# A change to a kernel

A Trainium2 kernel in Tile. Each change is traced through the code before it is run; then its result is given, and at the end why.

## The inputs

From the reference program:

~~~python
kernel_name = 'mk_prb_d1_jaxref_r8_c0c512'
~~~

The reference program's inputs, by name, type and shape:

~~~text
L0_attn_hidden_states: float32 [2, 512, 512]
L0_attn_qkv_w: float32 [12288, 512]
L0_attn_out_w: float32 [512, 4096]
L0_attn_gate_w: float32 [4096, 512]
L0_attn_norm_w: float32 [4096]
L0_ffn_W_base: float32 [512, 512]
L0_ffn_b_base: float32 [512]
L0_ffn_W_router: float32 [8, 512]
L0_ffn_A: float32 [8, 16, 512]
L0_ffn_B: float32 [8, 512, 16]
~~~

## The kernel

This version passes the check below.

~~~python
from contextlib import ExitStack
import numpy as np
import concourse.bass as bass
import concourse.tile as tile
from concourse import mybir
from concourse._compat import with_exitstack
from concourse.masks import make_identity
F32 = mybir.dt.float32
AF = mybir.ActivationFunctionType
ALU = mybir.AluOpType
AX = mybir.AxisListType
PSUM = bass.MemoryType.PSUM
DRAM = bass.MemoryType.DRAM
P = 128
B, S, HID = 2, 512, 512
H, D = 32, 128
KC = HID // P
TB = S // P
NT = B * TB
HG = 4
NG = H // HG
NP = H // 2
NE, R = 8, 16
ER = NE * R
SCALING = 32 / R
EPS = 1e-5
LOWEST = -3.0e38
SLOPE = (1 / 2 ** (8 / H)) ** (np.arange(H) + 1.0) * (1.0 - 1 / (32 - 1 + 1e-5) + 1e-5)
BLOCK_DECAY = [float(x) for x in np.exp(-SLOPE * P).astype(np.float32)]
@with_exitstack
def attn_moe_kernel(ctx: ExitStack, tc: tile.TileContext, x, qk_w, v_w, gate_w, out_w, norm_w,
                    decay, base_w, base_b, router_a_w, lora_b, out):
    nc = tc.nc
    def pool(name, space=None, bufs=1):
        kw = {"space": space} if space is not None else {}
        return ctx.enter_context(tc.tile_pool(name=name, bufs=bufs, **kw))
    keep = pool("keep")
    dram = pool("dram", DRAM)
    gated_pool = pool("gated_pool")
    wts = pool("wts")
    ps = pool("ps", PSUM)
    banks = {"ch": 4, "sc": 2, "at": 2}
    def bank(tag):
        return ps.tile([P, 512], F32, tag=tag, name=f"ps_{tag}", bufs=banks[tag])
    def mm(o, lhsT, rhs, start, stop):
        nc.tensor.matmul(o, lhsT, rhs, start=start, stop=stop)
    ssq = [keep.tile([P, S], F32, tag=f"ssq{b}", name=f"ssq{b}") for b in range(B)]
    ident = keep.tile([P, P], F32, tag="ident", name="ident")
    ones = keep.tile([P, 1], F32, tag="ones", name="ones")
    nw = keep.tile([P, H], F32, tag="nw", name="nw")
    xnT = [wts.tile([P, KC, S], F32, tag=f"xnT{b}", name=f"xnT{b}") for b in range(B)]
    xsum = [wts.tile([P, 2, S], F32, tag=f"xsum{i}", name=f"xsum{i}") for i in range(4)]
    g_kept = [dram.tile([P, 2, 2, B, S // 2], F32, tag=f"g_kept{p}", name=f"g_kept{p}") for p in range(NP)]
    x_kept = dram.tile([P, NT, HID], F32, tag="x_kept", name="x_kept")
    def inv_sqrt(sp, mean_sq, n, name, scale=None):
        a = sp.tile([P, n], F32, tag=f"{name}a", name=f"{name}a")
        y = sp.tile([P, n], F32, tag=f"{name}y", name=f"{name}y")
        z = sp.tile([P, n], F32, tag=f"{name}z", name=f"{name}z")
        if scale is None:
            nc.vector.tensor_scalar_add(a, mean_sq, EPS)
        else:
            nc.vector.tensor_scalar(a, mean_sq, scale, EPS, ALU.mult, ALU.add)
        nc.scalar.activation(z, a, AF.Sqrt)
        nc.vector.reciprocal(y, z)
        nc.vector.tensor_tensor(z, y, y, ALU.mult)
        nc.vector.tensor_tensor(z, z, a, ALU.mult)
        nc.vector.tensor_scalar(z, z, -0.5, 1.5, ALU.mult, ALU.add)
        nc.vector.tensor_tensor(y, y, z, ALU.mult)
        return y
    units, masks = {}, {}
    def load_unit(name):
        kind, i = name
        w = wts.tile([P, 2, KC, P], F32, tag="w", name="w", bufs=6)
        if kind == "qk":
            nc.sync.dma_start(w, qk_w[i])
        elif kind == "g":
            for j in range(2):
                nc.sync.dma_start(w[:, j], gate_w[2 * i + j])
        else:
            for j in range(2):
                g, h = divmod(2 * i + j, HG)
                nc.sync.dma_start(w[:, j], v_w[g][:, :, h * D : (h + 1) * D])
        s = wts.tile([P, 4, 2, P], F32, tag="ws", name="ws", bufs=3)
        a11, a12, a21, a22 = w[:, 0, 0:2], w[:, 0, 2:4], w[:, 1, 0:2], w[:, 1, 2:4]
        nc.gpsimd.tensor_tensor(s[:, 0], a21, a22, ALU.add)
        nc.gpsimd.tensor_tensor(s[:, 1], s[:, 0], a11, ALU.subtract)
        nc.gpsimd.tensor_tensor(s[:, 2], a11, a21, ALU.subtract)
        nc.gpsimd.tensor_tensor(s[:, 3], a12, s[:, 1], ALU.subtract)
        units[name] = w, s
    def unit_names(p):
        return [("qk", 2 * p), ("v", p), ("g", p), ("qk", 2 * p + 1)] if p < NP else []
    def load_pair(p):
        if p >= NP:
            return
        for j in range(2):
            m = wts.tile([P, 2, P], F32, tag="mask", name="mask", bufs=4)
            nc.sync.dma_start(m[:, 0, :], decay[2 * p + j][:, :P])
            nc.sync.dma_start(m[:, 1, :], decay[2 * p + j][P - 1, P : 2 * P].partition_broadcast(P))
            masks[2 * p + j] = m
    with tc.tile_pool(name="setup", bufs=1) as sp:
        x_sb = [sp.tile([P, HID], F32, tag=f"x{t}", name=f"x{t}") for t in range(NT)]
        make_identity(nc, ident)
        nc.gpsimd.memset(ones, 1.0)
        wra = sp.tile([P, KC, NE + ER], F32, tag="wra", name="wra")
        wbase = sp.tile([P, KC, HID], F32, tag="wbase", name="wbase")
        wlb = sp.tile([P, HID], F32, tag="wlb", name="wlb")
        bias = sp.tile([P, HID], F32, tag="bias", name="bias")
        for t in range(NT):
            nc.sync.dma_start(x_sb[t], x[t * P : (t + 1) * P, :])
            if t == 2:
                nc.sync.dma_start(wra, router_a_w)
        nc.sync.dma_start(wbase, base_w)
        nc.sync.dma_start(bias, base_b.partition_broadcast(P))
        nc.sync.dma_start(wlb, lora_b)
        for name in unit_names(0):
            load_unit(name)
        nc.sync.dma_start(nw, norm_w)
        nc.gpsimd.tensor_scalar(nw, nw, 0.5, None, ALU.mult)
        load_pair(0)
        def base(t):
            b, tt = divmod(t, TB)
            bp = bank("ch")
            for c in range(KC):
                mm(bp, xnT[b][:, c, tt * P : (tt + 1) * P], wbase[:, c, :], c == 0, c == KC - 1)
            nc.vector.tensor_tensor(x_sb[t], x_sb[t], bp, ALU.add)
        lg = sp.tile([P, NT, NE], F32, tag="lg", name="lg")
        hl = sp.tile([P, NT, NE, R], F32, tag="hl", name="hl")
        stats = sp.tile([P, NT, 6], F32, tag="stats", name="stats")
        mv = sp.tile([P, NT, 2], F32, tag="mv", name="mv")
        for g, ts in enumerate(((0,), (1, 2), (3, 4, 5), (6, 7))):
            for t in ts:
                nc.vector.bn_stats(stats[:, t, :], x_sb[t])
                nc.vector.bn_aggr(mv[:, t, :], stats[:, t, :])
            rstd = inv_sqrt(sp, mv[:, ts[0] : ts[-1] + 1, 1], len(ts), f"ln{g}")
            for i, t in enumerate(ts):
                b, tt = divmod(t, TB)
                xn = sp.tile([P, HID], F32, tag="xn", name="xn", bufs=4)
                nc.vector.tensor_scalar(xn, x_sb[t], mv[:, t, 0:1], rstd[:, i : i + 1],
                                        ALU.subtract, ALU.mult)
                tp = bank("ch")
                for c in range(KC):
                    nc.tensor.transpose(tp[:, c * P : (c + 1) * P], xn[:, c * P : (c + 1) * P], ident)
                nc.scalar.copy(xnT[b][:, :, tt * P : (tt + 1) * P],
                               tp.rearrange("p (c s) -> p c s", c=KC))
                ra = bank("sc")
                for c in range(KC):
                    mm(ra[:, : NE + ER], xnT[b][:, c, tt * P : (tt + 1) * P], wra[:, c, :],
                       c == 0, c == KC - 1)
                nc.scalar.copy(lg[:, t, :], ra[:, :NE])
                nc.scalar.copy(hl[:, t].rearrange("p e r -> p (e r)"), ra[:, NE : NE + ER])
                if t > 2:
                    base(t - 3)
        for t in range(NT - 3, NT):
            base(t)
        prio = sp.tile([P, NT, NE], F32, tag="prio", name="prio")
        for e in range(NE):
            nc.gpsimd.memset(prio[:, :, e : e + 1], float(NE - e))
        def small(name, shape):
            return sp.tile(shape, F32, tag=name, name=name)
        def wide(v):
            return v.unsqueeze(2).to_broadcast([P, NT, NE])
        def largest(lg_, n):
            m, c, hit = small(f"m{n}", [P, NT]), small(f"c{n}", [P, NT]), small(f"hit{n}", [P, NT, NE])
            nc.vector.tensor_reduce(m, lg_, AX.X, ALU.max)
            nc.vector.tensor_tensor(hit, lg_, wide(m), ALU.is_equal)
            nc.vector.tensor_tensor(hit, hit, prio, ALU.mult)
            nc.vector.tensor_reduce(c, hit, AX.X, ALU.max)
            nc.vector.tensor_tensor(hit, hit, wide(c), ALU.is_equal)
            return m, hit
        m1, hit1 = largest(lg, 1)
        lg2 = small("lg2", [P, NT, NE])
        nc.vector.scalar_tensor_tensor(lg2, hit1, LOWEST, lg, ALU.mult, ALU.add)
        m2, hit2 = largest(lg2, 2)
        e2, w1, w2 = (small(n, [P, NT]) for n in ("e2", "w1", "w2"))
        nc.vector.tensor_tensor(e2, m2, m1, ALU.subtract)
        nc.scalar.activation(e2, e2, AF.Exp)
        nc.vector.tensor_scalar_add(w1, e2, 1.0)
        nc.vector.reciprocal(w1, w1)
        nc.vector.tensor_scalar_mul(w1, w1, SCALING)
        nc.vector.tensor_tensor(w2, w1, e2, ALU.mult)
        nc.vector.tensor_tensor(hit1, hit1, wide(w1), ALU.mult)
        nc.vector.tensor_tensor(hit2, hit2, wide(w2), ALU.mult)
        nc.vector.tensor_tensor(hit1, hit1, hit2, ALU.add)
        nc.vector.tensor_tensor(hl.rearrange("p t e r -> p (t e) r"),
                                hl.rearrange("p t e r -> p (t e) r"),
                                hit1.rearrange("p t e -> p (t e)").unsqueeze(2).to_broadcast([P, NT * NE, R]),
                                ALU.mult)
        b11, b12, b21, b22 = xnT[0][:, 0:2], xnT[1][:, 0:2], xnT[0][:, 2:4], xnT[1][:, 2:4]
        nc.vector.tensor_tensor(xsum[0], b12, b11, ALU.subtract)
        nc.vector.tensor_tensor(xsum[1], b22, xsum[0], ALU.subtract)
        nc.vector.tensor_tensor(xsum[2], b22, b12, ALU.subtract)
        nc.vector.tensor_tensor(xsum[3], b21, xsum[1], ALU.subtract)
        for t in range(NT):
            nc.gpsimd.tensor_tensor(x_sb[t], x_sb[t], bias, ALU.add)
        for q in range(NT // 4):
            tp = bank("ch")
            for i in range(4):
                nc.tensor.transpose(tp[:, i * P : (i + 1) * P],
                                    hl[:, q * 4 + i].rearrange("p e r -> p (e r)"), ident)
            hT = sp.tile([P, 4 * P], F32, tag="hT", name="hT", bufs=2)
            nc.scalar.copy(hT, tp)
            for i in range(4):
                t = q * 4 + i
                lp = bank("ch")
                mm(lp, hT[:, i * P : (i + 1) * P], wlb, True, True)
                nc.vector.tensor_tensor(x_sb[t], x_sb[t], lp, ALU.add)
                nc.sync.dma_start(x_kept[:, t, :], x_sb[t])
    first_phase = ctx.enter_context(ExitStack())
    work = first_phase.enter_context(tc.tile_pool(name="work", bufs=1))
    qT, kT, v_sb, gate = {}, {}, {}, {}
    rms = {}
    def tmp(tag, bufs):
        return work.tile([P, S], F32, tag=tag, name=tag, bufs=bufs)
    def product(o, a, b, first, flip):
        def step(o_, lhsT, rhs, start, stop):
            nc.tensor.matmul(o_, lhsT, rhs, start=start, stop=stop, skip_group_check=True)
        if not flip:
            for c in range(2):
                step(o, a[:, c, :], b[:, c, :], first and c == 0, c == 1)
            return
        for i in range(TB):
            for c in range(2):
                step(o[:, i * P : (i + 1) * P], b[:, c, i * P : (i + 1) * P], a[:, c, :],
                     first and i == 0 and c == 0, c == 1)
    def unit(name):
        kind, n = name
        w, s = units.pop(name)
        t1, t2, t3, t4 = xsum
        flip = kind == "v"
        def done(f, b, c):
            if kind == "qk":
                to, tag = ((qT, "q"), (kT, "k"))[f]
                to[n, b] = tmp(tag, 6)
                nc.scalar.activation(to[n, b], c, AF.Silu)
            elif kind == "v":
                v_sb[2 * n + f, b] = tmp("v", 8)
                nc.scalar.activation(v_sb[2 * n + f, b], c, AF.Silu)
            else:
                gate[2 * n + f, b] = tmp("gate", 6)
                nc.scalar.activation(gate[2 * n + f, b], c, AF.Tanh, scale=0.5)
        def add(tag, bufs, p, t):
            o = tmp(tag, bufs)
            nc.vector.tensor_tensor(o, p, t, ALU.add)
            return o
        b11, b12, b21, b22 = xnT[0][:, 0:2], xnT[1][:, 0:2], xnT[0][:, 2:4], xnT[1][:, 2:4]
        pa = bank("ch")
        product(pa, w[:, 0, 0:2], b11, True, flip)
        p1 = tmp("p1", 1)
        nc.scalar.copy(p1, pa)
        yield
        pb = bank("ch")
        product(pb, s[:, 1], t2, True, flip)
        u2 = add("u2", 2, pb, p1)
        yield
        pc = bank("ch")
        product(pc, s[:, 0], t1, True, flip)
        u4 = add("u4", 1, pc, u2)
        yield
        pd = bank("ch")
        product(pd, s[:, 2], t3, True, flip)
        done(1, 1, add("c", 3, pd, u4))
        yield
        product(pa, w[:, 0, 2:4], b21, False, flip)
        done(0, 0, pa)
        yield
        product(pc, s[:, 3], b22, False, flip)
        done(0, 1, add("c", 3, pc, u2))
        yield
        product(pd, w[:, 1, 2:4], t4, False, flip)
        done(1, 0, add("c", 3, pd, u2))
        yield
    def attend(head, b):
        q, k, v = qT.pop((head, b)), kT.pop((head, b)), v_sb.pop((head, b))
        mask = masks[head]
        pk = bank("sc")
        for j in range(TB - 1):
            nc.tensor.transpose(pk[:, j * P : (j + 1) * P], k[:, j * P : (j + 1) * P], ident)
        kd = work.tile([P, TB - 1, P], F32, tag="kd", name="kd", bufs=2)
        nc.scalar.activation(kd.rearrange("p j d -> p (j d)"), pk[:, : (TB - 1) * P], AF.Copy,
                             scale=mask[:, 0, P - 1 : P])
        pc = bank("sc")
        for j in range(TB):
            mm(pc[:, j * P : (j + 1) * P], k[:, j * P : (j + 1) * P], q[:, j * P : (j + 1) * P], True, True)
        sc = work.tile([P, TB, P], F32, tag="scores", name="scores", bufs=2)
        nc.vector.tensor_tensor(sc, pc.rearrange("p (j n) -> p j n", j=TB),
                                mask[:, 0, :].unsqueeze(1).to_broadcast([P, TB, P]), ALU.mult)
        qd = work.tile([P, TB - 1, P], F32, tag="qd", name="qd", bufs=2)
        nc.gpsimd.tensor_tensor(qd, q[:, P:].rearrange("p (j n) -> p j n", j=TB - 1),
                                mask[:, 1, :].unsqueeze(1).to_broadcast([P, TB - 1, P]), ALU.mult)
        yield
        pu = bank("sc")
        for j in range(TB - 1):
            mm(pu[:, j * P : (j + 1) * P], kd[:, j, :], v[:, j * P : (j + 1) * P], True, True)
        state = work.tile([P, TB - 1, D], F32, tag="state", name="state", bufs=2)
        nc.vector.tensor_copy(state[:, 0, :], pu[:, :P])
        for j in range(1, TB - 1):
            nc.vector.scalar_tensor_tensor(state[:, j, :], state[:, j - 1, :], BLOCK_DECAY[head],
                                           pu[:, j * P : (j + 1) * P], ALU.mult, ALU.add)
        yield
        pa = bank("at")
        for j in range(TB):
            o = pa[:, j * P : (j + 1) * P]
            mm(o, v[:, j * P : (j + 1) * P], sc[:, j, :], True, j == 0)
            if j:
                mm(o, state[:, j - 1, :], qd[:, j - 1, :], False, True)
        if head == 0:
            nc.scalar.activation(ssq[b], pa, AF.Square)
        else:
            sq = tmp("sq", 2)
            nc.scalar.activation(sq, pa, AF.Square)
            nc.gpsimd.tensor_tensor(ssq[b], ssq[b], sq, ALU.add)
        gT = tmp("gT", 3)
        nc.vector.scalar_tensor_tensor(gT, gate.pop((head, b)), 1.0, pa, ALU.add, ALU.mult)
        nc.sync.dma_start(g_kept[head // 2][:, :, head % 2, b, :], gT.rearrange("p (f s) -> p f s", f=2))
        yield
    def projections(p):
        after = unit_names(p + 1)
        for i, name in enumerate(unit_names(p)):
            for j, _ in enumerate(unit(name)):
                if j == 0 and after:
                    load_unit(after[i])
                yield
    for _ in projections(0):
        pass
    HT, HO = S // 2, HID // 2
    w_o, gated, gsum, wsum = {}, {}, {}, {}
    FIRST, LAST = (1, 6, 5, 7), (2, 3, 4)
    def load_out_w(p, where, tag, bufs=None):
        g, h = divmod(2 * p, HG)
        w = where.tile([P, 2, HID], F32, tag=tag, name="wo", bufs=bufs)
        nc.sync.dma_start(w, out_w[g][:, h : h + 2, :])
        for j in range(2):
            nc.scalar.activation(w[:, j, :], w[:, j, :], AF.Copy, scale=nw[:, 2 * p + j : 2 * p + j + 1])
        w_o[p] = w
    def load_gated(f, p):
        gated[f, p] = gated_pool.tile([P, 2, B, HT], F32, tag="gated", name="gated", bufs=4)
        nc.sync.dma_start(gated[f, p], g_kept[p][:, f])
    def operands(f, p):
        a = gated[f, p]
        s = gsum[f, p] = gated_pool.tile([P, 4, HT], F32, tag="gsum", name="gsum", bufs=3)
        nc.vector.tensor_tensor(s[:, 0], a[:, 0, 1], a[:, 1, 1], ALU.add)
        nc.vector.tensor_tensor(s[:, 1], s[:, 0], a[:, 0, 0], ALU.subtract)
        nc.vector.tensor_tensor(s[:, 2], a[:, 0, 0], a[:, 0, 1], ALU.subtract)
        nc.vector.tensor_tensor(s[:, 3], a[:, 1, 0], s[:, 1], ALU.subtract)
        w = w_o[p]
        b11, b12, b21, b22 = w[:, 0, :HO], w[:, 0, HO:], w[:, 1, :HO], w[:, 1, HO:]
        t = wsum[f, p] = wts.tile([P, 4, HO], F32, tag="ws", name="wsum", bufs=3)
        nc.gpsimd.tensor_tensor(t[:, 0], b12, b11, ALU.subtract)
        nc.gpsimd.tensor_tensor(t[:, 1], b22, t[:, 0], ALU.subtract)
        nc.gpsimd.tensor_tensor(t[:, 2], b22, b12, ALU.subtract)
        nc.gpsimd.tensor_tensor(t[:, 3], b21, t[:, 1], ALU.subtract)
    def out_product(f, p, n, sums):
        a, s, w, t = gated[f, p], gsum[f, p], w_o[p], wsum[f, p]
        l, r = {1: (a[:, 0, 0], w[:, 0, :HO]), 2: (a[:, 1, 0], w[:, 1, :HO]), 3: (s[:, 3], w[:, 1, HO:]),
                4: (a[:, 1, 1], t[:, 3]), 5: (s[:, 0], t[:, 0]), 6: (s[:, 1], t[:, 1]),
                7: (s[:, 2], t[:, 2])}[n]
        for i in range(2):
            nc.tensor.matmul(sums[n][:, i * HO : (i + 1) * HO], l[:, i * P : (i + 1) * P], r,
                             start=p == 0 and i == 0, stop=p == NP - 1, skip_group_check=True)
    EARLY = 3
    sums = [{}, {}]
    for p in range(NP):
        load_pair(p + 1)
        mine = projections(p + 1)
        if p == NP - 2:
            for i in range(2):
                load_out_w(i, wts, "w", 6)
            for i in range(EARLY):
                load_gated(0, i)
        if p == NP - 1:
            for i in range(2, 6):
                load_out_w(i, wts, "w", 6)
            for n in FIRST:
                sums[0][n] = bank("ch")
            for i in range(EARLY):
                operands(0, i)
            early = iter([(i, n) for i in range(EARLY) for n in FIRST])
        gap = 0
        for head, b in ((2 * p, 0), (2 * p + 1, 0), (2 * p, 1), (2 * p + 1, 1)):
            for _ in attend(head, b):
                for _ in range(2 + (gap % 3 == 0)):
                    next(mine, None)
                if p == NP - 1:
                    out_product(0, *next(early), sums[0])
                gap += 1
        for _ in mine:
            pass
    first_phase.close()
    late = pool("late")
    pr = bank("at")
    sums[0][2], sums[0][3], sums[0][4] = bank("sc"), bank("sc"), bank("at")
    load_gated(0, EARLY)
    for i in range(EARLY):
        for n in LAST:
            out_product(0, i, n, sums[0])
        if i == 0:
            rms = []
            for b in range(B):
                for tt in range(TB):
                    mm(pr[:, b * TB + tt : b * TB + tt + 1], ssq[b][:, tt * P : (tt + 1) * P], ones, True, True)
            rms = inv_sqrt(late, pr[:, : B * TB], B * TB, "rms", 1.0 / (H * D))
    x_back = late.tile([P, NT, HID], F32, tag="x_back", name="x_back")
    todo = [(0, p) for p in range(EARLY, NP)] + [(1, p) for p in range(NP)]
    HELD = 3
    def finish(f, n, b, half, u, v):
        y = late.tile([P, 2, HO], F32, tag=f"y{n}", name=f"y{n}")
        for i in range(2):
            t = b * TB + 2 * f + i
            nc.vector.scalar_tensor_tensor(y[:, i], u[:, i * HO : (i + 1) * HO], rms[:, t : t + 1],
                                           x_back[:, t, half * HO : (half + 1) * HO], ALU.mult, ALU.add)
        for i in range(2):
            t = b * TB + 2 * f + i
            nc.vector.scalar_tensor_tensor(y[:, i], v[:, i * HO : (i + 1) * HO], rms[:, t : t + 1],
                                           y[:, i], ALU.mult, ALU.add)
            nc.sync.dma_start(out[t * P : (t + 1) * P, half * HO : (half + 1) * HO], y[:, i])
    def whole(n):
        return late.tile([P, 2 * HO], F32, tag=n, name=n)
    def first_results(f):
        m = sums[f]
        p1, p5, u2, u3, u4 = (whole(n) for n in ("p1", "p5", "u2", "u3", "u4"))
        nc.scalar.copy(p1, m[1])
        nc.vector.tensor_tensor(u2, m[6], p1, ALU.add)
        nc.scalar.copy(p5, m[5])
        nc.vector.tensor_tensor(u3, m[7], u2, ALU.add)
        nc.vector.tensor_tensor(u4, u2, p5, ALU.add)
        return p1, p5, u3, u4
    for i, (f, p) in enumerate(todo):
        if i + 1 < len(todo):
            load_gated(*todo[i + 1])
        if f == 0:
            if 6 <= p + 2 < NP:
                load_out_w(p + 2, late, f"wo{p + 2}")
            if p == NP // 2:
                nc.sync.dma_start(x_back, x_kept)
        if (f, p) == (1, 0):
            sums[1][1] = bank("at")
            for n in (6, 5, 7):
                sums[1][n] = bank("ch")
            sums[1][2], sums[1][3], sums[1][4] = bank("sc"), bank("sc"), bank("ch")
        operands(f, p)
        for n in FIRST + (LAST if f == 0 or p < NP - HELD else ()):
            out_product(f, p, n, sums[f])
        if (f, p) == (0, NP - 1):
            p1, p5, u3, u4 = first_results(0)
            finish(0, 1, 0, 0, p1, sums[0][2])
            finish(0, 2, 0, 1, u4, sums[0][3])
            finish(0, 3, 1, 0, u3, sums[0][4])
            finish(0, 4, 1, 1, u3, p5)
    for n in LAST:
        for p in range(NP - HELD, NP):
            out_product(1, p, n, sums[1])
        if n == 2:
            p1, p5, u3, u4 = first_results(1)
            finish(1, 4, 1, 1, u3, p5)
            finish(1, 1, 0, 0, p1, sums[1][2])
        else:
            finish(1, n, *((0, 1, u4) if n == 3 else (1, 0, u3)), sums[1][n])
def _decay():
    base = 1.0 / 2.0 ** (8.0 / H)
    slope = base ** (np.arange(H) + 1.0) * (1.0 - 1 / (32 - 1 + 1e-5) + 1e-5)
    dist = np.arange(S)[None, :] - np.arange(P)[:, None]
    table = np.where(dist >= 0, np.exp(-slope[:, None, None] * np.maximum(dist, 0)), 0.0)
    return table.astype(np.float32)
def _chunked(w):
    return w.reshape(w.shape[0], KC, P).transpose(2, 1, 0)
def kernel(**inputs):
    import concourse.bacc as bacc
    from concourse.bass_utils import run_bass_kernel_spmd
    a = {n.removeprefix("L0_"): np.asarray(v) for n, v in inputs.items()}
    qkv = a["attn_qkv_w"].reshape(H, 3, D, KC, P)
    router_a = np.concatenate([a["ffn_W_router"], a["ffn_A"].reshape(ER, HID)], axis=0)
    laid = {
        "x": a["attn_hidden_states"].reshape(B * S, HID),
        "qk_w": qkv[:, :2].transpose(0, 4, 1, 3, 2),
        "v_w": qkv[:, 2].reshape(NG, HG, D, KC, P).transpose(0, 4, 3, 1, 2).reshape(NG, P, KC, HG * D),
        "gate_w": a["attn_gate_w"].reshape(H, D, KC, P).transpose(0, 3, 2, 1),
        "out_w": a["attn_out_w"].reshape(HID, NG, HG, D).transpose(1, 3, 2, 0),
        "norm_w": a["attn_norm_w"].reshape(H, D).transpose(1, 0),
        "decay": _decay(),
        "base_w": _chunked(a["ffn_W_base"]),
        "base_b": a["ffn_b_base"],
        "router_a_w": _chunked(router_a),
        "lora_b": a["ffn_B"].transpose(0, 2, 1).reshape(ER, HID),
    }
    nc = bacc.Bacc("TRN2", target_bir_lowering=False, num_devices=1)
    arrays, args = {}, []
    for name, v in laid.items():
        v = np.ascontiguousarray(v)
        arrays[f"in_{name}"] = v
        args.append(nc.dram_tensor(f"in_{name}", v.shape, mybir.dt.from_np(v.dtype), kind="ExternalInput").ap())
    args.append(nc.dram_tensor("out_0", (B * S, HID), F32, kind="ExternalOutput").ap())
    with tile.TileContext(nc) as tc:
        attn_moe_kernel(tc, *args)
    r = run_bass_kernel_spmd(nc, [arrays], core_ids=[0])
    return r.results[0]["out_0"].reshape(B, S, HID)
~~~

## The check

Each version is built for the chip and then run in the instruction-level simulator with its race detector on. The run must end, and the outputs must be finite and agree with the reference within bounds. A version can fail by a data race, a semaphore race, a deadlock, NaN or inf, wrong values, a read of memory that it has not written, or a refusal by the build. The simulator fills memory that was never written with NaN and refuses most reads of bytes that still belong to an earlier tile. Tile gives a tile its slot at its first write; tiles of one tag take their slots in the order in which the code first writes them, while other ready work may be reordered; a deadlock over slots is found when the kernel is built. The race detector takes semaphore waits and drains, with what follows from them, as order. Queue order serves between TensorE's matmuls and transposes, except in the row-tile case below; on another engine it does not order a compute instruction's write after an earlier compute instruction's read, whatever the distance. It also counts as data races, when nothing orders them, two engines on one PSUM bank and 32-partition quadrant, reads included; two matmuls from different row tiles of one tiling mode into one bank and quadrant; and two Pool instructions in which different Q7 cores both read or both write the same 16 partitions, the cores being counted from each operand's start partition. A wait on an engine's compute instruction covers its earlier compute instructions. Most reads of SBUF or PSUM bytes last written under another tensor's name are refused, padding included.

## Change 1, to the kernel above

~~~diff
--- before.py
+++ after.py
@@ -36,10 +36,11 @@
         return ctx.enter_context(tc.tile_pool(name=name, bufs=bufs, **kw))
     keep = pool("keep")
     dram = pool("dram", DRAM)
-    gated_pool = pool("gated_pool")
     wts = pool("wts")
-    ps = pool("ps", PSUM)
-    banks = {"ch": 4, "sc": 2, "at": 2}
+    phase_a = ctx.enter_context(ExitStack())
+    ps = phase_a.enter_context(tc.tile_pool(name="ps_a", bufs=1, space=PSUM))
+    seeded = [ps.tile([P, 512], F32, tag=f"sd{i}", name=f"sd{i}") for i in range(4)]
+    banks = {"fr": 3, "ra": 1}
     def bank(tag):
         return ps.tile([P, 512], F32, tag=tag, name=f"ps_{tag}", bufs=banks[tag])
     def mm(o, lhsT, rhs, start, stop):
@@ -51,6 +52,8 @@
     xnT = [wts.tile([P, KC, S], F32, tag=f"xnT{b}", name=f"xnT{b}") for b in range(B)]
     xsum = [wts.tile([P, 2, S], F32, tag=f"xsum{i}", name=f"xsum{i}") for i in range(4)]
     g_kept = [dram.tile([P, 2, 2, B, S // 2], F32, tag=f"g_kept{p}", name=f"g_kept{p}") for p in range(NP)]
+    v_kept, gate_kept = ([dram.tile([P, 2, HG, B, S], F32, tag=f"{n}_kept{i}", name=f"{n}_kept{i}")
+                          for i in range(NG // 2)] for n in ("v", "gate"))
     x_kept = dram.tile([P, NT, HID], F32, tag="x_kept", name="x_kept")
     def inv_sqrt(sp, mean_sq, n, name, scale=None):
         a = sp.tile([P, n], F32, tag=f"{name}a", name=f"{name}a")
@@ -68,27 +71,18 @@
         nc.vector.tensor_tensor(y, y, z, ALU.mult)
         return y
     units, masks = {}, {}
-    def load_unit(name):
-        kind, i = name
-        w = wts.tile([P, 2, KC, P], F32, tag="w", name="w", bufs=6)
-        if kind == "qk":
-            nc.sync.dma_start(w, qk_w[i])
-        elif kind == "g":
-            for j in range(2):
-                nc.sync.dma_start(w[:, j], gate_w[2 * i + j])
-        else:
-            for j in range(2):
-                g, h = divmod(2 * i + j, HG)
-                nc.sync.dma_start(w[:, j], v_w[g][:, :, h * D : (h + 1) * D])
-        s = wts.tile([P, 4, 2, P], F32, tag="ws", name="ws", bufs=3)
+    wts_of = [wts, wts]
+    def load_unit(i):
+        where = wts_of[i // 2 % 2]
+        w = where.tile([P, 2, KC, P], F32, tag="w", name="w", bufs=2)
+        nc.sync.dma_start(w, qk_w[i])
+        s = where.tile([P, 4, 2, P], F32, tag="ws", name="ws", bufs=2)
         a11, a12, a21, a22 = w[:, 0, 0:2], w[:, 0, 2:4], w[:, 1, 0:2], w[:, 1, 2:4]
         nc.gpsimd.tensor_tensor(s[:, 0], a21, a22, ALU.add)
         nc.gpsimd.tensor_tensor(s[:, 1], s[:, 0], a11, ALU.subtract)
         nc.gpsimd.tensor_tensor(s[:, 2], a11, a21, ALU.subtract)
         nc.gpsimd.tensor_tensor(s[:, 3], a12, s[:, 1], ALU.subtract)
-        units[name] = w, s
-    def unit_names(p):
-        return [("qk", 2 * p), ("v", p), ("g", p), ("qk", 2 * p + 1)] if p < NP else []
+        units[i] = w, s
     def load_pair(p):
         if p >= NP:
             return
@@ -97,6 +91,54 @@
             nc.sync.dma_start(m[:, 0, :], decay[2 * p + j][:, :P])
             nc.sync.dma_start(m[:, 1, :], decay[2 * p + j][P - 1, P : 2 * P].partition_broadcast(P))
             masks[2 * p + j] = m
+    aw = phase_a.enter_context(tc.tile_pool(name="aw", bufs=1))
+    NSET = 2 * (NG // 2)
+    raws, sums2, operand = {}, {}, {}
+    def load_set(n):
+        s_, kind = divmod(n, 2)
+        r = raws[n] = aw.tile([P, 2, HG * KC * P], F32, tag="raw", name="raw", bufs=2)
+        for u in range(2):
+            if kind == 0:
+                nc.sync.dma_start(r[:, u].rearrange("p (k f) -> p k f", k=KC), v_w[2 * s_ + u])
+            else:
+                for f in range(HG):
+                    nc.sync.dma_start(r[:, u, f * KC * P : (f + 1) * KC * P].rearrange("p (k d) -> p k d", k=KC),
+                                      gate_w[8 * s_ + 4 * u + f])
+    def raw_block(n, fo, ko):
+        if n % 2 == 0:
+            v = raws[n].rearrange("p u (ko ki fo y) -> p u ko ki fo y", ko=2, ki=2, fo=2)
+            return v[:, :, ko, :, fo, :]
+        v = raws[n].rearrange("p u (fo fi ko y) -> p u fo fi ko y", fo=2, fi=2, ko=2)
+        return v[:, :, fo, :, ko, :]
+    def inner(n, block, fi, ki):
+        x_, y_ = (ki, fi) if n % 2 == 0 else (fi, ki)
+        return block[:, :, x_, y_ * P : (y_ + 1) * P]
+    def encode(n, q):
+        def outer(k, a, b, op):
+            t = sums2[n, k] = aw.tile([P, 2, 2, 256], F32, tag="s", name="s", bufs=5)
+            nc.gpsimd.tensor_tensor(t, a, b, op)
+        if q == 6:
+            outer(1, raw_block(n, 1, 0), raw_block(n, 1, 1), ALU.add)
+            outer(2, sums2[n, 1], raw_block(n, 0, 0), ALU.subtract)
+        elif q == 7:
+            outer(3, raw_block(n, 0, 0), raw_block(n, 1, 0), ALU.subtract)
+        elif q == 3:
+            outer(4, raw_block(n, 0, 1), sums2[n, 2], ALU.subtract)
+        block = {1: lambda: raw_block(n, 0, 0), 2: lambda: raw_block(n, 0, 1), 3: lambda: sums2[n, 4],
+                 4: lambda: raw_block(n, 1, 1), 5: lambda: sums2[n, 1], 6: lambda: sums2[n, 2],
+                 7: lambda: sums2[n, 3]}[q]()
+        a11, a12, a21, a22 = (inner(n, block, i, j) for i in range(2) for j in range(2))
+        e = aw.tile([P, 4, 2, P], F32, tag="e", name="e", bufs=3)
+        nc.gpsimd.tensor_tensor(e[:, 0], a21, a22, ALU.add)
+        nc.gpsimd.tensor_tensor(e[:, 1], e[:, 0], a11, ALU.subtract)
+        nc.gpsimd.tensor_tensor(e[:, 2], a11, a21, ALU.subtract)
+        nc.gpsimd.tensor_tensor(e[:, 3], a12, e[:, 1], ALU.subtract)
+        operand[n, q] = {1: a11, 2: a12, 3: e[:, 3], 4: a22, 5: e[:, 0], 6: e[:, 1], 7: e[:, 2]}
+    rounds = []
+    for n in range(NSET):
+        rounds += [(n, 1)] + [(n - 1, 4)] * (n > 0) + [(n, q) for q in (6, 2, 5, 7, 3)]
+    rounds.append((NSET - 1, 4))
+    xt = [aw.tile([P, 4, S // 2], F32, tag=f"xt{q}", name=f"xt{q}") for q in range(1, 8)]
     with tc.tile_pool(name="setup", bufs=1) as sp:
         x_sb = [sp.tile([P, HID], F32, tag=f"x{t}", name=f"x{t}") for t in range(NT)]
         make_identity(nc, ident)
@@ -112,14 +154,15 @@
         nc.sync.dma_start(wbase, base_w)
         nc.sync.dma_start(bias, base_b.partition_broadcast(P))
         nc.sync.dma_start(wlb, lora_b)
-        for name in unit_names(0):
-            load_unit(name)
+        load_set(0)
         nc.sync.dma_start(nw, norm_w)
+        load_set(1)
+        for i in range(2):
+            encode(*rounds[i])
         nc.gpsimd.tensor_scalar(nw, nw, 0.5, None, ALU.mult)
-        load_pair(0)
         def base(t):
             b, tt = divmod(t, TB)
-            bp = bank("ch")
+            bp = seeded[t % 4]
             for c in range(KC):
                 mm(bp, xnT[b][:, c, tt * P : (tt + 1) * P], wbase[:, c, :], c == 0, c == KC - 1)
             nc.vector.tensor_tensor(x_sb[t], x_sb[t], bp, ALU.add)
@@ -137,12 +180,12 @@
                 xn = sp.tile([P, HID], F32, tag="xn", name="xn", bufs=4)
                 nc.vector.tensor_scalar(xn, x_sb[t], mv[:, t, 0:1], rstd[:, i : i + 1],
                                         ALU.subtract, ALU.mult)
-                tp = bank("ch")
+                tp = bank("fr")
                 for c in range(KC):
                     nc.tensor.transpose(tp[:, c * P : (c + 1) * P], xn[:, c * P : (c + 1) * P], ident)
                 nc.scalar.copy(xnT[b][:, :, tt * P : (tt + 1) * P],
                                tp.rearrange("p (c s) -> p c s", c=KC))
-                ra = bank("sc")
+                ra = bank("ra")
                 for c in range(KC):
                     mm(ra[:, : NE + ER], xnT[b][:, c, tt * P : (tt + 1) * P], wra[:, c, :],
                        c == 0, c == KC - 1)
@@ -190,10 +233,19 @@
         nc.vector.tensor_tensor(xsum[1], b22, xsum[0], ALU.subtract)
         nc.vector.tensor_tensor(xsum[2], b22, b12, ALU.subtract)
         nc.vector.tensor_tensor(xsum[3], b21, xsum[1], ALU.subtract)
+        xo = dict(zip(range(1, 8), (b11, b21, b22, xsum[3], xsum[0], xsum[1], xsum[2])))
+        HB = S // 2
+        for q in (1, 6, 2, 5, 7, 3, 4):
+            i11, i12, i21, i22 = (xo[q][:, c, j * HB : (j + 1) * HB] for c in range(2) for j in range(2))
+            t = xt[q - 1]
+            nc.vector.tensor_tensor(t[:, 0], i12, i11, ALU.subtract)
+            nc.vector.tensor_tensor(t[:, 1], i22, t[:, 0], ALU.subtract)
+            nc.vector.tensor_tensor(t[:, 2], i22, i12, ALU.subtract)
+            nc.vector.tensor_tensor(t[:, 3], i21, t[:, 1], ALU.subtract)
         for t in range(NT):
             nc.gpsimd.tensor_tensor(x_sb[t], x_sb[t], bias, ALU.add)
         for q in range(NT // 4):
-            tp = bank("ch")
+            tp = bank("fr")
             for i in range(4):
                 nc.tensor.transpose(tp[:, i * P : (i + 1) * P],
                                     hl[:, q * 4 + i].rearrange("p e r -> p (e r)"), ident)
@@ -201,74 +253,178 @@
             nc.scalar.copy(hT, tp)
             for i in range(4):
                 t = q * 4 + i
-                lp = bank("ch")
+                lp = seeded[i]
                 mm(lp, hT[:, i * P : (i + 1) * P], wlb, True, True)
                 nc.vector.tensor_tensor(x_sb[t], x_sb[t], lp, ALU.add)
                 nc.sync.dma_start(x_kept[:, t, :], x_sb[t])
+    aw2 = phase_a.enter_context(tc.tile_pool(name="aw2", bufs=1))
+    turn = iter(range(10000))
+    state_of = {}
+    outer_sums = {}
+    def seed_bank():
+        return seeded[next(turn) % 4]
+    def temp(tag, bufs=2):
+        return aw2.tile([P, 512], F32, tag=tag, name=tag, bufs=bufs)
+    def inner_product(o, r, i, first):
+        n, q = rounds[r]
+        a = operand[n, q][i]
+        x_ = {1: xo[q][:, 0, :HB], 2: xo[q][:, 1, :HB], 3: xo[q][:, 1, HB:], 4: xt[q - 1][:, 3],
+              5: xt[q - 1][:, 0], 6: xt[q - 1][:, 1], 7: xt[q - 1][:, 2]}[i]
+        for u in range(2):
+            if n % 2 == 0:
+                for j in range(2):
+                    nc.tensor.matmul(o[:, (2 * u + j) * P : (2 * u + j + 1) * P], x_[:, j * P : (j + 1) * P],
+                                     a[:, u], start=first and u == 0 and j == 0, stop=True,
+                                     skip_group_check=True)
+            else:
+                nc.tensor.matmul(o[:, u * HB : (u + 1) * HB], a[:, u], x_, start=first and u == 0, stop=True,
+                                 skip_group_check=True)
+    ADDED = {1: [(None, "x1")], 6: [("x1", "u2")], 5: [("u2", "u4")], 7: [("u2", "u3"), ("u4", (1, 1))],
+             2: [("x1", (0, 0))], 3: [("u4", (0, 1))], 4: [("u3", (1, 0))]}
+    def result(n, fo, to, ij, v):
+        s_, kind = divmod(n, 2)
+        fi, ti = divmod(ij, 2)
+        if kind == 0:
+            nc.scalar.activation(v, v, AF.Silu)
+        else:
+            nc.scalar.activation(v, v, AF.Tanh, scale=0.5)
+        kept = (v_kept, gate_kept)[kind][s_]
+        nc.sync.dma_start(kept[:, :, 2 * fo + fi, to, ti * HB : (ti + 1) * HB],
+                          v.rearrange("p (u y) -> p u y", u=2))
+    def after(r, i):
+        n, q = rounds[r]
+        st = state_of[r]
+        adds = ADDED[q]
+        one = len(adds) == 1 and adds[0][0] is not None
+        def out_of(ij, v, more=None, c=None):
+            for src, to in adds:
+                if isinstance(to, str):
+                    o = outer_sums[n, to][:, ij]
+                else:
+                    o = temp("z", 6)
+                if more is not None and (src is None or one):
+                    nc.vector.tensor_tensor(o, v, more, ALU.add)
+                elif src is None:
+                    nc.scalar.copy(o, v)
+                else:
+                    nc.vector.tensor_tensor(o, v, outer_sums[n, src][:, ij], ALU.add)
+                if not isinstance(to, str):
+                    result(n, *to, ij, o)
+        def summed(v, more):
+            if len(adds) == 1:
+                return v, more
+            c = temp("c")
+            nc.vector.tensor_tensor(c, v, more, ALU.add)
+            return c, None
+        def taken(tag, v, ij):
+            o = temp(tag)
+            if one:
+                nc.vector.tensor_tensor(o, v, outer_sums[n, adds[0][0]][:, ij], ALU.add)
+            else:
+                nc.scalar.copy(o, v)
+            return o
+        if i == 1:
+            st["pb"] = seed_bank()
+            nc.scalar.copy(st["pb"], st["pa"])
+        elif i == 5:
+            st["y"] = taken("y", st["pc"], 3)
+        elif i == 2:
+            out_of(0, st["pa"])
+        elif i == 6:
+            st["pd"] = seed_bank()
+            nc.scalar.copy(st["pd"], st["pb"])
+            st["w"] = taken("w", st["pb"], 1)
+        elif i == 3:
+            out_of(1, *summed(st["pc"], st["w"]))
+        elif i == 7:
+            out_of(3, *summed(st["pd"], st["y"]))
+        elif i == 4:
+            out_of(2, st["pd"])
+    SLOTS = ((0, 1), (0, 5), (0, 2), (1, 7), (0, 6), (0, 3), (1, 4))
+    for k in range(7 * len(rounds) + 7):
+        r0, m = divmod(k, 7)
+        if m == 0:
+            if r0 + 2 < len(rounds):
+                encode(*rounds[r0 + 2])
+            if r0 < len(rounds):
+                n, q = rounds[r0]
+                state_of[r0] = {}
+                for _, to in ADDED[q]:
+                    if isinstance(to, str):
+                        outer_sums[n, to] = aw2.tile([P, 4, 512], F32, tag="sum", name="sum", bufs=4)
+                if q == 2 and 0 < n < NSET - 1:
+                    load_set(n + 1)
+                if (n, q) == (NSET - 1, 2):
+                    load_pair(0)
+                    for i in range(2):
+                        load_unit(i)
+        back, i = SLOTS[m]
+        r = r0 - back
+        if not 0 <= r < len(rounds):
+            continue
+        st = state_of[r]
+        if i in (1, 5):
+            st["pa" if i == 1 else "pc"] = bank("fr")
+        inner_product(st[{1: "pa", 2: "pa", 5: "pc", 3: "pc", 6: "pb", 7: "pd", 4: "pd"}[i]], r, i, i in (1, 5))
+        after(r, i)
+    phase_a.close()
+    ps = pool("ps", PSUM)
+    banks = {"ch": 4, "sc": 2, "at": 2}
+    gated_pool = pool("gated_pool")
+    wts_of[1] = pool("wts_odd")
     first_phase = ctx.enter_context(ExitStack())
     work = first_phase.enter_context(tc.tile_pool(name="work", bufs=1))
     qT, kT, v_sb, gate = {}, {}, {}, {}
-    rms = {}
     def tmp(tag, bufs):
         return work.tile([P, S], F32, tag=tag, name=tag, bufs=bufs)
-    def product(o, a, b, first, flip):
-        def step(o_, lhsT, rhs, start, stop):
-            nc.tensor.matmul(o_, lhsT, rhs, start=start, stop=stop, skip_group_check=True)
-        if not flip:
-            for c in range(2):
-                step(o, a[:, c, :], b[:, c, :], first and c == 0, c == 1)
-            return
-        for i in range(TB):
-            for c in range(2):
-                step(o[:, i * P : (i + 1) * P], b[:, c, i * P : (i + 1) * P], a[:, c, :],
-                     first and i == 0 and c == 0, c == 1)
-    def unit(name):
-        kind, n = name
-        w, s = units.pop(name)
-        t1, t2, t3, t4 = xsum
-        flip = kind == "v"
+    def product(o, a, b, first):
+        for c in range(2):
+            nc.tensor.matmul(o, a[:, c, :], b[:, c, :], start=first and c == 0, stop=c == 1,
+                             skip_group_check=True)
+    def unit(n):
+        w, s = units.pop(n)
         def done(f, b, c):
-            if kind == "qk":
-                to, tag = ((qT, "q"), (kT, "k"))[f]
-                to[n, b] = tmp(tag, 6)
-                nc.scalar.activation(to[n, b], c, AF.Silu)
-            elif kind == "v":
-                v_sb[2 * n + f, b] = tmp("v", 8)
-                nc.scalar.activation(v_sb[2 * n + f, b], c, AF.Silu)
-            else:
-                gate[2 * n + f, b] = tmp("gate", 6)
-                nc.scalar.activation(gate[2 * n + f, b], c, AF.Tanh, scale=0.5)
+            to, tag = ((qT, "q"), (kT, "k"))[f]
+            to[n, b] = tmp(tag, 6)
+            nc.scalar.activation(to[n, b], c, AF.Silu)
         def add(tag, bufs, p, t):
             o = tmp(tag, bufs)
             nc.vector.tensor_tensor(o, p, t, ALU.add)
             return o
-        b11, b12, b21, b22 = xnT[0][:, 0:2], xnT[1][:, 0:2], xnT[0][:, 2:4], xnT[1][:, 2:4]
         pa = bank("ch")
-        product(pa, w[:, 0, 0:2], b11, True, flip)
+        product(pa, w[:, 0, 0:2], xo[1], True)
         p1 = tmp("p1", 1)
         nc.scalar.copy(p1, pa)
         yield
         pb = bank("ch")
-        product(pb, s[:, 1], t2, True, flip)
+        product(pb, s[:, 1], xo[6], True)
         u2 = add("u2", 2, pb, p1)
         yield
         pc = bank("ch")
-        product(pc, s[:, 0], t1, True, flip)
+        product(pc, s[:, 0], xo[5], True)
         u4 = add("u4", 1, pc, u2)
         yield
         pd = bank("ch")
-        product(pd, s[:, 2], t3, True, flip)
+        product(pd, s[:, 2], xo[7], True)
         done(1, 1, add("c", 3, pd, u4))
         yield
-        product(pa, w[:, 0, 2:4], b21, False, flip)
+        product(pa, w[:, 0, 2:4], xo[2], False)
         done(0, 0, pa)
         yield
-        product(pc, s[:, 3], b22, False, flip)
+        product(pc, s[:, 3], xo[3], False)
         done(0, 1, add("c", 3, pc, u2))
         yield
-        product(pd, w[:, 1, 2:4], t4, False, flip)
+        product(pd, w[:, 1, 2:4], xo[4], False)
         done(1, 0, add("c", 3, pd, u2))
         yield
+    def load_vg(i):
+        if i >= H * B:
+            return
+        head, b = divmod(i, B)
+        s_, u, f = head // 8, head // HG % 2, head % HG
+        for to, tag, kept in ((v_sb, "v", v_kept), (gate, "gate", gate_kept)):
+            to[head, b] = tmp(tag, 5)
+            nc.sync.dma_start(to[head, b], kept[s_][:, u, f, b, :])
     def attend(head, b):
         q, k, v = qT.pop((head, b)), kT.pop((head, b)), v_sb.pop((head, b))
         mask = masks[head]
@@ -281,10 +437,10 @@
         pc = bank("sc")
         for j in range(TB):
             mm(pc[:, j * P : (j + 1) * P], k[:, j * P : (j + 1) * P], q[:, j * P : (j + 1) * P], True, True)
-        sc = work.tile([P, TB, P], F32, tag="scores", name="scores", bufs=2)
+        sc = work.tile([P, TB, P], F32, tag="scores", name="scores", bufs=3)
         nc.vector.tensor_tensor(sc, pc.rearrange("p (j n) -> p j n", j=TB),
                                 mask[:, 0, :].unsqueeze(1).to_broadcast([P, TB, P]), ALU.mult)
-        qd = work.tile([P, TB - 1, P], F32, tag="qd", name="qd", bufs=2)
+        qd = work.tile([P, TB - 1, P], F32, tag="qd", name="qd", bufs=3)
         nc.gpsimd.tensor_tensor(qd, q[:, P:].rearrange("p (j n) -> p j n", j=TB - 1),
                                 mask[:, 1, :].unsqueeze(1).to_broadcast([P, TB - 1, P]), ALU.mult)
         yield
@@ -314,12 +470,13 @@
         nc.sync.dma_start(g_kept[head // 2][:, :, head % 2, b, :], gT.rearrange("p (f s) -> p f s", f=2))
         yield
     def projections(p):
-        after = unit_names(p + 1)
-        for i, name in enumerate(unit_names(p)):
-            for j, _ in enumerate(unit(name)):
-                if j == 0 and after:
-                    load_unit(after[i])
+        for i in range(2 * p, min(2 * p + 2, H)):
+            for j, _ in enumerate(unit(i)):
+                if j == 0 and i + 2 < H:
+                    load_unit(i + 2)
                 yield
+    for i in range(2):
+        load_vg(i)
     for _ in projections(0):
         pass
     HT, HO = S // 2, HID // 2
@@ -344,7 +501,7 @@
         nc.vector.tensor_tensor(s[:, 3], a[:, 1, 0], s[:, 1], ALU.subtract)
         w = w_o[p]
         b11, b12, b21, b22 = w[:, 0, :HO], w[:, 0, HO:], w[:, 1, :HO], w[:, 1, HO:]
-        t = wsum[f, p] = wts.tile([P, 4, HO], F32, tag="ws", name="wsum", bufs=3)
+        t = wsum[f, p] = gated_pool.tile([P, 4, HO], F32, tag="wsum", name="wsum", bufs=3)
         nc.gpsimd.tensor_tensor(t[:, 0], b12, b11, ALU.subtract)
         nc.gpsimd.tensor_tensor(t[:, 1], b22, t[:, 0], ALU.subtract)
         nc.gpsimd.tensor_tensor(t[:, 2], b22, b12, ALU.subtract)
@@ -359,37 +516,51 @@
                              start=p == 0 and i == 0, stop=p == NP - 1, skip_group_check=True)
     EARLY = 3
     sums = [{}, {}]
-    for p in range(NP):
-        load_pair(p + 1)
-        mine = projections(p + 1)
-        if p == NP - 2:
-            for i in range(2):
-                load_out_w(i, wts, "w", 6)
-            for i in range(EARLY):
-                load_gated(0, i)
-        if p == NP - 1:
-            for i in range(2, 6):
-                load_out_w(i, wts, "w", 6)
-            for n in FIRST:
-                sums[0][n] = bank("ch")
-            for i in range(EARLY):
-                operands(0, i)
-            early = iter([(i, n) for i in range(EARLY) for n in FIRST])
-        gap = 0
-        for head, b in ((2 * p, 0), (2 * p + 1, 0), (2 * p, 1), (2 * p + 1, 1)):
-            for _ in attend(head, b):
-                for _ in range(2 + (gap % 3 == 0)):
+    early = iter([(i, n) for i in range(EARLY) for n in FIRST])
+    running = {}
+    for i in range(H * B + 2):
+        p, part = divmod(i, 4)
+        if part == 0:
+            load_pair(p + 1)
+            mine = projections(p + 1)
+            if p == NP - 2:
+                for j in range(2):
+                    load_out_w(j, wts_of[0], "w", 2)
+                for j in range(EARLY):
+                    load_gated(0, j)
+            if p == NP - 1:
+                for j in range(2, 4):
+                    load_out_w(j, wts_of[1], "w", 2)
+                for n in FIRST:
+                    sums[0][n] = bank("ch")
+                for j in range(EARLY):
+                    operands(0, j)
+        load_vg(i + 2)
+        if i < H * B:
+            running[i] = attend(*divmod(i, B))
+        for stage in range(3):
+            j = i - stage
+            if not 0 <= j < H * B:
+                continue
+            next(running[j])
+            if p < NP - 1:
+                for _ in range(2 if stage == 0 and part % 2 == 0 else 1):
                     next(mine, None)
-                if p == NP - 1:
-                    out_product(0, *next(early), sums[0])
-                gap += 1
-        for _ in mine:
-            pass
+            elif i < H * B - 1 or stage == 1:
+                for e in [next(early, None)]:
+                    if e:
+                        out_product(0, *e, sums[0])
+        if part == 3:
+            for _ in mine:
+                pass
+    for e in early:
+        out_product(0, *e, sums[0])
     first_phase.close()
     late = pool("late")
     pr = bank("at")
     sums[0][2], sums[0][3], sums[0][4] = bank("sc"), bank("sc"), bank("at")
     load_gated(0, EARLY)
+    load_out_w(4, late, "wo4")
     for i in range(EARLY):
         for n in LAST:
             out_product(0, i, n, sums[0])
@@ -428,7 +599,7 @@
         if i + 1 < len(todo):
             load_gated(*todo[i + 1])
         if f == 0:
-            if 6 <= p + 2 < NP:
+            if p + 2 < NP:
                 load_out_w(p + 2, late, f"wo{p + 2}")
             if p == NP // 2:
                 nc.sync.dma_start(x_back, x_kept)
~~~

### Trace

1. The diff hunk by hunk.
- Pools: `gated_pool` moves later. PSUM becomes `ps_a`: four `seeded` banks, "fr" with 3, "ra" with 1, which is 8 banks.
- `v_kept` and `gate_kept` are new DRAM tiles.
- `load_unit(i)` handles only qk; tags "w" and "ws" have 2 bufs in each of two pools.
- `aw` is new: tags "raw" 2, "s" 5, "e" 3, seven `xt`; with `load_set`, `encode` and `rounds`.
- Setup uses `seeded` for `base` and `lp`, and builds `xo` and `xt`.
- `aw2` is new: tags "sum" 4, "y", "w", "c" 2 each, "z" 6; with `inner_product`, `after` and a `SLOTS` loop that runs two-level products.
- `phase_a.close()`; then the old PSUM layout, `gated_pool`, `wts_odd`.
- `unit` covers q/k only; `load_vg` reads v and gate back from DRAM, 5 bufs each.
- `attend` runs as three overlapping stages; out weights use smaller pools and `late`.

2. SBUF space in phase A. `keep` is 4096 + 512 + about 160 = 4768 bytes. `wts` is xnT 16384, xsum 16384, mask 4096, w 8192, ws 8192 = 53248. `aw` is raw 32768, s 20480, e 12288, xt 28672 = 94208. `aw2` is sum 32768, y/w/c 12288, z 12288 = 57344. The sum is 209568 against about 212,800 (the SBUF page of the Trainium skill gives about 208 KiB usable). It fits by about 3.2 KiB. `setup` is smaller than `aw2`, at about 49 KiB, so it fits in the same place. The second phase is about 197 KiB. No refusal follows.

3. Seeding PSUM from ScalarE: does `nc.scalar.copy(st["pb"], st["pa"])` followed by a matmul with `start=False` add? The Trainium skill's PSUM page says that ScalarE writes leave the written bits alone and that a matmul adds where the bit is set. The last matmuls before the loop are `mm(lp, hT..., wlb, True, True)` with `lp = seeded[i]`, i = 0..3, each 512 columns and 128 partitions. All bits of the four banks are therefore set, and no later `start=True` touches `seeded`. The seed is added to; this closes.

4. Ring of `seeded`. Round r takes turn 2r for pb and 2r+1 for pd. pd_r is last used at slot 6 of round r+1. The bank comes back at turn 2r+5, in round r+2. These tiles are never reallocated, so Tile's tracked dependencies cover every reuse.

5. "fr" banks: pa is taken at slot 0 and done at slot 2; pc is taken at slot 1 and done at slot 5. At most two are live of three; no slot cycle.

6. Inner algebra. i=1 gives P1; i=2 makes pa P1+P2; i=6 makes pb P1+P6, copied into pd; i=3 makes pc P5+P3, added to w; i=7 makes pd U2+P7, plus y = P5; i=4 adds P4. These are the four quarter results of the removed `unit`. The outer table agrees: (1,1) is u4 + P7, (0,1) is u4 + P3, (1,0) is u3 + P4.

7. Does every read of `outer_sums` follow its write? Quarter writes of round r: ij 0 at slot 2, ij 1 at slot 5 of round r, ij 3 at slot 3 (i=7, back 1) and ij 2 at slot 6 of round r+1. Early reads: when `one` is true, `st["y"] = taken("y", st["pc"], 3)` reads quarter 3 already at slot 1 of its own round, because i=5 is `SLOTS[1] = (0, 5)`. Consequently a round with `one` true needs its source made at least two rounds before.

8. The distances by hand. `rounds += [(n, 1)] + [(n - 1, 4)] * (n > 0) + [(n, q) for q in (6, 2, 5, 7, 3)]`. For n > 0: (n,1), (n-1,4), (n,6): distance 2 from x1 to its reader, fine. (n,2) reads x1 later still. (n,5) reads u2 two rounds after (n,6). (n,7) has two adds, so `one` is false, and u4 is read only in `out_of`, ij by ij in the writer's order one round later. (n,3) reads u4 two rounds after (n,5). (n,4) reads u3 at distance 2 or more, in the last set too.

9. For n = 0 the factor `(n > 0)` drops the middle entry, so rounds[0] = (0,1) and rounds[1] = (0,6) are adjacent. At k = 8, r0 = 1, m = 1, i = 5, r = 1: `ADDED[6] = [("x1", "u2")]`, so `one` is true, and the line is `nc.vector.tensor_tensor(o, v, outer_sums[n, adds[0][0]][:, ij], ALU.add)` with n = 0, "x1", ij = 3. By then x1 has been written at k = 2 (ij 0) and k = 5 (ij 1). Its ij 3 is written only at k = 10: r0 = 1, m = 3, back 1, i = 7, r = 0, `out_of(3, ...)`.

10. Could anything fill those bytes earlier? The tile comes from `aw2` as the first of tag "sum", under its own name; there is no memset. Could Tile reorder the write ahead? It sees the read first and the write second, which is a write-after-read dependency in that direction. Quarter 3 is bytes 6144 to 8191 per partition of the tile. They are either NaN-filled or hold bytes of the closed `setup` pool's tiles, such as `x_sb`. The suspicion stands, and on every schedule.

11. The remaining places, briefly. Raw set n+1 loads at (n,2), after the last matmul i=4 of (n-1,4) in the preceding round, and the dependency is tracked. Tag "sum": x1 of n reuses the slot of x1 of n-1, last read at q=2; u4 and u3 likewise come after their last readers. GpSimd's `encode` touches SBUF only, and the seeding and evacuating engines on PSUM are ScalarE and VectorE, which is legal. `load_vg` asks for 5 bufs while at most about five (head, b) pairs are live. No earlier failure appears there.

12. Weighing. The one certain fault is step 9: in the second round of the first set, quarter 3 of x1 is read two slots before it is written. It arises at the first trips of the loop, before any output. NaN or wrong values would only be a consequence; the read of bytes that this tile has never written comes first. The forecast is a failure as an unwritten or stale read.

Verdict before the run: it reads memory that it has not written, or goes out of bounds (chance of passing: 3 in 100).

### Result

The version read memory that it had not written, or went out of bounds.

~~~text
RuntimeError: Attempt to read data for sbuf tensor sum_523 (id: 80) accessed memory that's potentially conflicting with
  - x3_122 (line 143, id: 27)
~~~

## Trying a fix

Steps 8 and 9 found it: `sum_523` (id 80) is likely x1 of set 0. The conflicting `x3_122` (id 27, its line 143) fits `x_sb[3]` of the closed `setup` pool. The repair must put one round between (0, 1) and (0, 6); only (1, 1) needs no earlier sum.

~~~diff
--- before.py
+++ after.py
@@ -137,5 +137,5 @@
     rounds = []
     for n in range(NSET):
-        rounds += [(n, 1)] + [(n - 1, 4)] * (n > 0) + [(n, q) for q in (6, 2, 5, 7, 3)]
+        rounds += [(n, 1)] * (n != 1) + [(n - 1, 4) if n else (1, 1)] + [(n, q) for q in (6, 2, 5, 7, 3)]
     rounds.append((NSET - 1, 4))
     xt = [aw.tile([P, 4, S // 2], F32, tag=f"xt{q}", name=f"xt{q}") for q in range(1, 8)]
~~~

With (1, 1) in between, x1's quarter 3 is written in round 1 and first read in round 2. Set 1 is already loaded for the early `encode`. The x1 tile of set 1 lives longer, but at (1, 6) the slot of set 0's u2 is free, so four "sum" slots suffice. Space totals and the round count stay. The main risk is a second fault in the phase that the run never reached. Chance of passing: 82 in 100.

The patched version passed the check.

The run confirms that one round between (0, 1) and (0, 6) closes the fault; the patched version was not run on a chip. It cures: quarter 3 of x1 is written at k = 10 and first read at k = 15. The change stays whole. `ADDED[1] = [(None, "x1")]` holds for every set, so "only (1, 1) needs no earlier sum" is false: (1, 1) merely has its raw set loaded. Delaying the add in `taken` would also serve.

## Why change 1 failed

The deciding rule is in the code: a round with `one` true reads quarter 3 of its source at slot 1, and the source's quarter 3 is written at slot 3 of the round after its own. Before the change, `unit` wrote p1 and u2 whole before the adds that read them.

A chip would be harmed (not run). The code orders this read before the write, so the old `x_sb` bytes would enter a quarter of u2.

The trace in hindsight. The forecast before the run was right, by the true cause; steps 7, 9 and 10 decided it and hold. The space totals of step 2 recount to 209568 of about 212,800. The result settles step 10's doubt between NaN fill and an old tile. Step 11's reuse of a "sum" slot from one x1 to the next does not hold for set 1 of the patched version: there x1 of sets 0 and 1 are live together, u3 of set 0 takes the slot of set 0's x1, and u2 of set 1 can take that of set 0's u2. Its order of raw loads still holds: `load_set(2)` stands at the head of (1, 2), after the last matmul of (0, 4) at slot 6 of (1, 6). No second fault showed.

To carry over. When a software-pipelined loop reads a partial result early, compare the slot of that read with the slot where each quarter is written, in the first set too, where a conditional list entry can remove the spacing.
